# A change to a kernel

A Trainium2 kernel in raw Bass. Each change is traced through the code before it is run; then its result is given, and at the end why.

## The inputs

From the reference program:

~~~python
kernel_name = 'mk_vit_tower_d2_tok_img768_r4_566277'
~~~

The reference program's inputs, by name, type and shape:

~~~text
x: float32 [32, 3, 96, 96]
L0_tok_W: float32 [192, 768]
L0_tok_b: float32 [192]
L0_attn_W_q: float32 [192, 192]
L0_attn_W_k: float32 [192, 192]
L0_attn_W_v: float32 [192, 192]
L0_ffn_input_ids: int32 [1, 512]
L0_ffn_gate_w: float32 [192, 8]
L0_ffn_gate_bias: float32 [8]
L0_ffn_w1: float32 [8, 192, 768]
L0_ffn_w2: float32 [8, 768, 192]
L0_ffn_w3: float32 [8, 192, 768]
L0_ffn_w1s: float32 [192, 768]
L0_ffn_w2s: float32 [768, 192]
L0_ffn_w3s: float32 [192, 768]
L1_attn_Wq: float32 [192, 192]
L1_attn_Wk: float32 [192, 192]
L1_attn_Wv: float32 [192, 192]
L1_attn_Wu: float32 [192, 192]
L1_attn_Wg: float32 [36, 192]
L1_attn_Wo: float32 [192, 192]
L1_attn_prior_mu: float32 [1, 1, 12, 16]
L1_attn_prior_log_tau: float32 [1, 1, 12, 1]
L1_ffn_shared_gate: float32 [192, 384]
L1_ffn_shared_up: float32 [192, 384]
L1_ffn_shared_down: float32 [384, 192]
L1_ffn_routed_gate: float32 [3, 192, 384]
L1_ffn_routed_up: float32 [3, 192, 384]
L1_ffn_routed_down: float32 [3, 384, 192]
L1_ffn_router_w: float32 [192, 3]
L1_ffn_routing_bias: float32 [3]
~~~

## The kernel

This version passes the check below. Parts that the changes do not touch are left out, as marked.

~~~python
from contextlib import ExitStack
import concourse.bass as bass
from concourse import mybir
F32 = mybir.dt.float32
F32R = mybir.dt.float32r
I32 = mybir.dt.int32
ALU = mybir.AluOpType
ACT = mybir.ActivationFunctionType
AX = mybir.AxisListType
IMAGES, CHANNELS, SIDE, PATCH = 32, 3, 96, 16
SEQ = (SIDE // PATCH) ** 2
TOK = IMAGES * SEQ
D = 192
P = 128
TILES = TOK // P
CH = 3
CHW = TOK // CH
PATCH_K = CHANNELS * PATCH * PATCH // P
GI = 3
GW = GI * SEQ
GROUPS = -(-IMAGES // GI)
XW = GROUPS * GW
BATCHES = [(0, 4), (4, 8), (8, GROUPS)]
HALF = D // 2
HEADS = 12
HD = D // HEADS
QKVG = 4 * D + 2 * HEADS
L1H = QKVG // 2 // 2 * 2
SLOT = 64
E0, F0 = 8, 768
E1, F1 = 3, 384
E1P = 4
PICKS = 2
WT = 256
WORKS = (PICKS * TOK - E0) // WT + E0
# ... lines 36 to 41 stand in the diff
LN_BANKS = (((5, 6), (7, 0), (1, 2)), ((4, 5), (6, 7), (4, 5)), ((0, 1), (6, 7), (0, 1)), ((3, 4), (0, 1), (7, 4)))
ZW = 1536
C_ID = 0
C_MASK = C_ID + P
C_TRI = C_MASK + GW
C_COS = C_TRI + GW
C_SIN = C_COS + HD
C_T = C_SIN + HD
C_RT = C_T + 1
C_NRT = C_RT + 1
C_LOW = C_NRT + 1
C_BEFORE = C_LOW + E0 * E0
C_ONE = C_BEFORE + P
C_FULL = C_ONE + P
C_WORK = C_FULL + FULL
NCONST = C_WORK + WORKS
R_TOKB = 0
R_GB = R_TOKB + D
R_RB = R_GB + E0
R_MU = R_RB + E1P
R_TAU = R_MU + D
NROWS = R_TAU + HEADS
PAIRS = [(g, min(g + 2, GROUPS)) for g in range(0, GROUPS, 2)]
CHAIN = [("us", 0), ("us", 1), ("st", 0), ("us", 2), ("et", 0), ("us", 3), ("cum", 0), ("st", 1), ("us", 4),
         ("et", 1), ("us", 5), ("cum", 1), ("st", 2), ("et", 2), ("cum", 2)]
CHAIN_AT = (0, 0, 0, 1, 2, 3, 4, 5, 7, 8, 10)
CHAIN_IN = ((10,), (11,), (12,), (), (13,), (14,))
CHAIN_BANK = [6 + i % 2 if i < CHAIN_AT[-1] else 7 for i in range(len(CHAIN))]
BATCH_OF = [b for b, (g0, g1) in enumerate(BATCHES) for _ in range(g0, g1)]
OUT_ORDER = [(k, n) for c in range(CH) for k, n in [("t", g) for g in range(*BATCHES[c])] +
             [("f", t) for t in range(3 * c, 3 * c + 3)]]
OUT_BANKS = [7] * 7 + [(5, 6, 7)[i % 3] for i in range(7)] + [(6, 5)[i % 2] for i in range(6)]
OUTPUT = [(k, n, OUT_BANKS[i], next((OUT_ORDER[j] for j in range(i - 1, -1, -1) if OUT_BANKS[j] == OUT_BANKS[i]),
                                    None)) for i, (k, n) in enumerate(OUT_ORDER)]
OUT_AT = {7: (0, 1, 2), 8: (3, 4, 5), 9: (6,)}
class Moe:
    def __init__(self, experts, width):
        self.works = experts + 1
        self.width = width
        self.fc = width // P
        self.cols = 4 * width + self.fc * D
        self.pieces = 4 + 2
MOE0, MOE1 = Moe(E0, F0), Moe(E1, F1)
class Steps:
    def __init__(self, eng, sem):
        self.eng, self.sem, self.n = eng, sem, 0
    def step(self, ins):
        ins.then_inc(self.sem, 1)
        self.n += 1
    def settle(self):
        self.eng.wait_ge(self.sem, self.n)
    def link(self, ins):
        self.step(ins)
        self.settle()
def tower(nc, patches, tokw, consts, rows, wa, l1w, wo, moe0w, moe0d, moe1w, xs, ys, out):
    with ExitStack() as ctx:
        def sb(name, shape, dt=F32, scope=ctx):
            return scope.enter_context(nc.sbuf_tensor(name, shape, dt))
        def sem(name):
            return ctx.enter_context(nc.semaphore(name))
        bank = [ctx.enter_context(nc.psum_tensor(f"bank{i}", [P, 512], F32)) for i in range(8)]
        H = sb("H", [P, TILES, D])
        Y = sb("Y", [P, TILES, 256])
        with ExitStack() as s:
            X = sb("X", [P, 4 * XW], F32R, s)
        XB = sb("XB", [P, 4 * XW])
        X01h, X01l, X2h, X2l = (X[:, i * XW:(i + 1) * XW] for i in range(4))
        const = sb("const", [P, NCONST])
        row = sb("row", [P, NROWS])
        WAh = sb("WAh", [P, NWA], F32R)
        WAl = sb("WAl", [P, NWA], F32R)
        WA2 = sb("WA2", [P, NWA], F32R)
        with ExitStack() as s:
            L1w = sb("L1w", [P, 3 * QKVG], F32R, s)
        OT = sb("OT", [HALF, 2, XW])
        L1h, L1l, L12 = (L1w[:, i * QKVG:(i + 1) * QKVG] for i in range(3))
        wo_sb = sb("wo_sb", [HALF, 2, D])
        stat = sb("stat", [P, TILES, 6])
        mv = sb("mv", [P, TILES, 2])
        ve = sb("ve", [P, TILES])
# ... lines 122 to 229 left out
        moe_sems = [{k: sem(f"moe{m}_{k}") for k in names} for m, names in enumerate((
# ... lines 231 to 233 left out
        (l1_proj, l1_out, l1_chain, l1_read, l1_s, l1_ex, l1_eg, l1_tau, l1_zero) = (
            sem("l1_" + s) for s in ("proj", "out", "chain", "read", "s", "ex", "eg", "tau", "zero"))
        (l1_ra, l1_rb, l1_rope, l1_sq, l1_n2, l1_nr, l1_ck, l1_qw, l1_kw, l1_T, l1_Tc, l1_A, l1_Am, l1_O, l1_Oc) = (
# ... lines 237 to 241 left out
        def terms(weights, wcols, xcols):
            wh, wl, w2 = weights
            return [(X01h[:, xcols], wh[wcols]), (X01h[:, xcols], wl[wcols]), (X01l[:, xcols], wh[wcols]),
# ... lines 245 to 255 left out
        def _(sp):
# ... lines 257 to 317 left out
        def moe_pe(pe, m, W, A, S, n, odd, first, after=None):
# ... lines 319 to 387 left out
        def moe_weights_pool(pool, m, W, S, n, odd, pieces=None):
# ... lines 389 to 394 left out
        def moe_act(act, m, W, A, S, L, n, odd, first, last, n_pairs, after=None):
# ... lines 396 to 437 left out
        def moe_dve(dve, m, A, S, n, odd, first, weight, before, after=None):
# ... lines 439 to 459 left out
        def e_operands(n, c, w, cols):
            ws = [w["h"][cols], w["l"][cols], w["h"][cols], w["t"][cols], w["t"][cols]]
            if c is not None:
                xc = slice(c * CHW, (c + 1) * CHW)
                xpart = [X01h[:, xc], X01h[:, xc], X01l[:, xc], X2h[:, xc], X2l[:, xc]]
# ... lines 465 to 567 left out
        def e_dve(dve, q, qpar, width, freed, rows, before, between={}):
# ... lines 569 to 600 left out
        def _(pe):
# ... lines 602 to 626 left out
            wa3 = (WAh, WAl, WA2)
# ... lines 628 to 692 left out
            pe.wait_ge(r_sel, 1)
            nc.tensor.matmul(bank[7][:, 0:(TILES + 1) * E0], const[:, C_ONE:C_ONE + P], selsum[:], start=True,
                             stop=False)
            nc.tensor.matmul(bank[7][:, 0:TILES * E0], const[:, C_BEFORE:C_BEFORE + P], sel[:], start=False,
                             stop=True).then_inc(r_pos, 1)
            e_gate_up(pe, 1, 0, 0, 1, range(2, FC0))
            e_down(pe, 0, 0, 0, 0, True, 16)
            e_gate_up(pe, 2, 0, 0, 2)
            e_down(pe, 1, 1, 0, 0, True, 16)
            e_down(pe, 2, 0, 0, 0, True, 16)
            e_rows(pe, 1, 1, 32)
            def e_pe(n, par, x_loaded, w2_loaded, last=False):
                e_gate_up(pe, n + 2, n, par, None)
                if not last:
                    e_rows(pe, n + 1, 1 - par, x_loaded)
                if w2_loaded is not None:
                    e_down(pe, n + 1, 1 - par, n - 1, 1 - par, False, w2_loaded)
            e_pe(1, 1, 32, None)
            e_pe(2, 0, 64, 16)
            e_pe(3, 1, 64, 32)
            e_pe(4, 0, 96, 32)
            with pe.Fori(0, (WORKS - 6) // 2, 1) as i:
                e_pe(i * 2 + 5, 1, i * 32 + 96, i * 16 + 48)
                e_pe(i * 2 + 6, 0, i * 32 + 128, i * 16 + 48)
            e_pe(WORKS - 1, 1, 16 * WORKS, 8 * WORKS)
            e_pe(WORKS, 0, None, 8 * WORKS, last=True)
            e_down(pe, WORKS + 2, 0, WORKS, 0, False, 8 * WORKS + 16)
            transposes(2, 0)
            pe.wait_ge(split_lo, 4)
            l13 = (L1h, L1l, L12)
            def chain(i):
                kind, j = CHAIN[i]
                b = CHAIN_BANK[i]
                if i >= 2:
                    pe.wait_ge(l1_read, i - 1 if i < CHAIN_AT[-1] else i)
                if kind == "us":
                    g0, g1 = PAIRS[j]
                    pe.wait_ge(l1_out, 2 * g1)
                    for g in range(g0, g1):
                        last = nc.tensor.matmul(bank[b][0:GW, (g - g0) * D:(g - g0 + 1) * D], tri,
                                                QK[:, g, 2 * D:3 * D], start=True, stop=True)
                    last.then_inc(l1_chain, 1)
                    return
                g0, g1 = BATCHES[j]
                if kind == "st":
                    pe.wait_ge(l1_s, -(-g1 // 2))
                elif kind == "et":
                    pe.wait_ge(l1_ex, j + 1)
                else:
                    pe.wait_ge(l1_read, CHAIN.index(("et", j)) + 1)
                for g in range(g0, g1):
                    k = g - g0
                    if kind == "st":
                        last = nc.tensor.transpose(bank[b][0:HEADS, k * GW:(k + 1) * GW],
                                                   ES[:, g, HEADS:2 * HEADS], ident[0:GW, 0:GW])
                    elif kind == "et":
                        last = nc.tensor.transpose(bank[b][0:GW, k * HEADS:(k + 1) * HEADS],
                                                   sT[:, g * GW:(g + 1) * GW], ident[0:HEADS, 0:HEADS])
                    else:
                        last = nc.tensor.matmul(bank[b][0:GW, k * 2 * HEADS:(k + 1) * 2 * HEADS], tri, ES[:, g, :],
                                                start=True, stop=True)
                last.then_inc(l1_chain, 1)
            link = 0
            for g in range(GROUPS):
                if g == 3:
                    transposes(2, 1)
                elif g == 5:
                    pe.wait_ge(l1_out, 8)
                    transposes(2, 2)
                pe.wait_ge(ln_lo, 12 + 2 * -(-min((g + 1) * GW, TOK) // CHW) if g != 6 else 18)
                if g >= 3:
                    pe.wait_ge(l1_out, 2 * (g - 3) + 2)
                for half in range(2):
                    for i, (x, w) in enumerate(terms(l13, wcols2(half * L1H, (half + 1) * L1H),
                                                     slice(g * GW, (g + 1) * GW))):
                        last = nc.tensor.matmul(bank[(2 * g + half) % 6][0:GW, 0:L1H], x, w, start=(i == 0),
                                                stop=(i == 4))
                last.then_inc(l1_proj, 1)
                while link < CHAIN_AT[g]:
                    chain(link)
# ... lines 773 to 782 stand in the diff
                        (qw, kw)[i // 6][par][:, g % 2, 2 * (i % 6):2 * (i % 6) + 2, :].rearrange(
                            "p a b -> p (a b)"), ident[0:GW, 0:GW])
                    if i % 4 == 3:
                        last.then_inc(l1_T, 1)
            def head_A(g):
                pe.wait_ge(l1_Tc, 6 * g + 6)
                for p in range(6):
                    if g and p % 2 == 0:
                        pe.wait_ge(l1_Am, 3 * (g - 1) + p // 2 + 1)
                    last = nc.tensor.matmul(bank[3 + p // 2][0:GW, (p % 2) * 2 * GW:(p % 2 + 1) * 2 * GW],
                                            kT1[g % 2][:, p, :], qT1[g % 2][:, p, :, :].rearrange("p c q -> p (c q)"),
                                            start=True, stop=True)
                    if p % 2:
                        last.then_inc(l1_A, 1)
            def head_O(g):
                if g:
                    pe.wait_ge(l1_Oc, g)
                else:
                    pe.wait_ge(l1_read, CHAIN_AT[-1])
                for h in range(HEADS):
                    if h % 4 == 0:
                        pe.wait_ge(l1_Am, 3 * g + h // 4 + 1)
                    last = nc.tensor.matmul(bank[6][0:GW, h * HD:(h + 1) * HD], AT[g % 2][:, h, :],
                                            QK[:, g, 3 * D + h * HD:3 * D + (h + 1) * HD], start=True, stop=True)
                last.then_inc(l1_O, 1)
            def head_out(i):
                kind, n, b, used = OUTPUT[i]
                if i == 0:
                    pe.wait_ge(l1_read, len(CHAIN))
                if used is not None:
                    pe.wait_ge({"t": l1_oTc, "f": l1_h}[used[0]], used[1] + 1)
                if kind == "t":
                    pe.wait_ge(l1_on, BATCH_OF[n] + 1)
                    for half in range(2):
                        last = nc.tensor.transpose(bank[b][0:HALF, half * GW:(half + 1) * GW],
                                                   QK[:, n, 2 * D + half * HALF:2 * D + (half + 1) * HALF],
                                                   ident[0:GW, 0:GW])
                    last.then_inc(l1_oT, 1)
                else:
                    if n == 0:
                        pe.wait_ge(ld_wo, 16)
                    pe.wait_ge(l1_oTc, -(-(n + 1) * P // GW))
                    for half in range(2):
                        last = nc.tensor.matmul(bank[b][:, 0:D], OT[:, half, n * P:(n + 1) * P], wo_sb[:, half, :],
                                                start=(half == 0), stop=(half == 1))
                    last.then_inc(l1_f, 1)
            pe.wait_ge(l1_out, 2 * GROUPS)
            head_T(0)
            for g in range(GROUPS):
                outs = OUT_AT.get(g, ())
                if g + 1 < GROUPS:
                    head_T(g + 1)
                for i in outs[0:1]:
                    head_out(i)
                head_A(g)
                for i in outs[1:2]:
                    head_out(i)
                if g:
                    head_O(g - 1)
                for i in outs[2:3]:
                    head_out(i)
                for i in CHAIN_IN[g] if g < len(CHAIN_IN) else ():
                    chain(i)
            head_O(GROUPS - 1)
            transposes(3, 0)
            head_out(7)
            pe.wait_ge(l1_Oc, GROUPS)
            for i in range(8, 14):
                head_out(i)
            transposes(3, 1)
            for i in range(14, 20):
                head_out(i)
            def router1():
                transposes(3, 2)
                pe.wait_ge(ln_lo, 24)
                router(3 * D + E0, E1P, rt1_z)
            pe.wait_ge(ln_lo, 22)
            for n in range(MOE1.works):
                down = moe_pe(pe, MOE1, W1, A1, S1, n, n % 2, n == 0, router1 if n == 0 else None)
            down(E1, E1 % 2, 2)
        @block.scalar
        def _(act):
# ... lines 865 to 868 left out
            def high(k, c):
                act.wait_ge(ln_xt, 3 * k + c + 1)
                cols = slice(c * CHW, (c + 1) * CHW)
                for x, b in zip((X01h, X2h), LN_BANKS[k][c]):
# ... lines 873 to 880 left out
            for s, (wh, w2, n) in enumerate(((WAh, WA2, NWA), (L1h, L12, QKVG))):
# ... lines 882 to 965 left out
            def head_copies(g):
# ... lines 967 to 973 left out
                for c in range(2):
                    ps = slice(64 * c, 64 * c + 64)
                    nc.scalar.activation(q[ps, 0:4, c, :], src[ps], ACT.Copy).then_inc(l1_Tc, 1)
                act.wait_ge(l1_T, 3 * g + 2)
                src = bank[1][:, 0:4 * GW].rearrange("p (i q) -> p i q", q=GW)
                for c in range(2):
                    ps = slice(64 * c, 64 * c + 64)
                    nc.scalar.activation(q[ps, 4:6, c, :], src[ps, 0:2], ACT.Copy).then_inc(l1_Tc, 1)
                nc.scalar.activation(k[:, 0:2, :], src[:, 2:4], ACT.Copy).then_inc(l1_Tc, 1)
                act.wait_ge(l1_T, 3 * g + 3)
                src = bank[2][:, 0:4 * GW].rearrange("p (i q) -> p i q", q=GW)
                nc.scalar.activation(k[:, 2:6, :], src, ACT.Copy).then_inc(l1_Tc, 1)
# ... lines 986 to 996 left out
            def out_copies(steps):
                for i in steps:
                    kind, g, b, _ = OUTPUT[i]
# ... lines 1000 to 1063 left out
        def _(pool):
            nc.gpsimd.memset(zero[:], 0.0).then_inc(zero_set, 1)
            for x in (X01h, X01l, X2h, X2l):
                nc.gpsimd.memset(x[:, TOK:XW].bitcast(F32), 0.0).then_inc(pads, 1)
            for s, (st, wh, wl, w2, n) in enumerate(((0, WAh, WAl, WA2, NWA), (1, L1h, L1l, L12, QKVG))):
# ... lines 1069 to 1170 left out
        def _(dve):
# ... lines 1172 to 1190 left out
            def low(k, c):
                cols = slice(c * CHW, (c + 1) * CHW)
                for i, (xl, xh) in enumerate(((X01l, X01h), (X2l, X2h))):
# ... lines 1194 to 1518 left out
            def add_outputs(steps):
                for i in steps:
                    kind, t, b, _ = OUTPUT[i]
# ... lines 1522 to 1650 left out
~~~

## The check

Each version is built for the chip and then run in the instruction-level simulator with its race detector on. The run must end, and the outputs must be finite and agree with the reference within bounds. A version can fail by a data race, a semaphore race, a deadlock, NaN or inf, wrong values, a read of memory that it has not written, or a refusal by the build. The simulator fills memory that was never written with NaN and refuses most reads of bytes that still belong to an earlier tile.

## Change 1, to the kernel above

~~~diff
--- before.py
+++ after.py
@@ -36,6 +36,7 @@
 SLOTS = WORKS * WT
 FULL = -(-TOK // WT)
 LIMIT = 10.0
+FILL = 8
 SILU_LIMIT = 9.999546021312976
 NWA = 3 * D + E0 + E1P
 EPS = 1e-5
@@ -773,10 +774,13 @@
                     link += 1
             def head_T(g):
                 j, par = g // 2, g // 2 % 2
+                if g:
+                    pe.wait_ge(l1_Tc, 6 * g)
+                if g % 2 == 0:
+                    for _ in range(FILL):
+                        nc.tensor.matmul(bank[0][:, 0:512], WAh[:, 0:P], WAl[:, 0:512], start=True, stop=True)
                 pe.wait_ge(l1_qw, j + 1)
                 pe.wait_ge(l1_kw, j + 1)
-                if g:
-                    pe.wait_ge(l1_Tc, 6 * g)
                 for i in range(12):
                     last = nc.tensor.transpose(
                         bank[i // 4][:, (i % 4) * GW:(i % 4 + 1) * GW],
~~~

### Trace

1. The diff, hunk by hunk.
 - Hunk 1 adds `FILL = 8`, a Python constant beside `LIMIT`.
 - Hunk 2, in `head_T(g)`, moves `pe.wait_ge(l1_Tc, 6 * g)` ahead of the `l1_qw` and `l1_kw` waits. For even g it adds eight matmuls into `bank[0][:, 0:512]`, with `WAh[:, 0:P]` stationary and `WAl[:, 0:512]` moving. They carry no increment.

2. Name and trips. `FILL` does not collide with `FULL = -(-TOK // WT)` = 1152/256, rounded up to 5. `GROUPS` is 32/3 rounded up, 11, so even g are 0, 2, 4, 6, 8, 10: 48 extra matmuls.

3. Are the operands legal? `NWA = 3 * D + E0 + E1P` = 576+8+4 = 588, so columns 0:128 and 0:512 lie inside the tensors. Both are F32R over 128 partitions. The output is 128 x 512 F32, 2048 bytes, exactly one bank, which the Trainium skill's PSUM page gives as the limit of one matmul. Stationary 128 wide and moving 512 are both in range.

4. Are the weights written and still alive? `WAh` and `WAl` are allocated without the scope argument, so they live in `ctx`; of the printed tensors only `X` and `L1w` are released, and their space goes to `XB` and `OT`. `wa3 = (WAh, WAl, WA2)` feeds the first layer's products on this same PE queue, long before `head_T`, and `terms` pairs `wh` and `wl` with the 128-partition `X01h`. The printed ACT and Pool loops over `(WAh, WA2, NWA)` and `(0, WAh, WAl, WA2, NWA)` stand at the head of their streams. `router(3 * D + E0, E1P, rt1_z)` follows the heads and is offset by the 3*D + E0 columns of that layout, which fits these tensors being kept to the end. Bodies left out cannot be inspected; no printed line rewrites them.

5. Is bank 0 free at g = 0, now that the fill precedes `l1_qw`? Projections use `bank[(2 * g + half) % 6]`: group 9 gives 18 % 6 = 0, group 10 gives banks 2 and 3. Group 9 half 0 is thus the last projection in bank 0. `pe.wait_ge(l1_out, 2 * GROUPS)`, 22, stands before `head_T(0)`. Two increments per group make that every evacuation; the same semaphore licenses reuse of a bank three groups later through `2 * (g - 3) + 2`. Normalisation transposes of k = 2, c = 2 also use banks 0 and 1, but `ln_lo` 18 precedes group 6's write to bank 0. The `l1_qw` wait was not needed for the bank.

6. Is it free at g = 2? The new first wait asks `l1_Tc` 12. Each `head_copies` adds 6: two from the `q[ps, 0:4, c, :]` loop, two from `q[ps, 4:6, c, :]`, one from `k[:, 0:2, :]`, one from `k[:, 2:6, :]`. Twelve therefore means groups 0 and 1 are fully copied, the bank 0 reads included. At g = 6 it is 36, at g = 10 it is 60; both cover group g-1. Had the wait stayed below, the fill would have met those reads; the move is what closes this.

7. Other users of bank 0 while heads run: `head_A` writes `bank[3 + p // 2]`, 3 to 5; `head_O` bank 6; `OUT_BANKS` holds 5, 6, 7; chain entries from index 10 use bank 7. `transposes(3, 1)` takes banks 0 and 1 only after the last `head_T`.

8. Fill against the transposes that follow. Both are on PE, and matmuls complete in program order, per the Trainium skill's TensorE page. The real transposes then cover columns 0:432, which is all the copies read (`4 * GW` = 432). Could the transposes add onto the fill? At g = 0 columns 0:396 already carried bits from projections, so they overwrite already. ACT cannot look early: it waits on `l1_T`, raised only after i = 3.

9. Could the reordered waits hang? PE issues nothing that signals between the three waits, and the fill signals nothing. The set of values required before the first transpose is unchanged, and so is every increment PE has made by then. No cycle arises, and no semaphore gains a second meaning.

10. Weighing: no fault was met. The riskiest access is the fill into bank 0 at even g > 0 against ACT's copies of group g-1, closed by the moved `pe.wait_ge(l1_Tc, 6 * g)`; at g = 0 the `l1_out` wait of 22 closes it. The remaining doubt is an unprinted rewrite of `WAh` or `WAl`. Forecast: the check is passed.

Verdict before the run: it passes the check (chance of passing: 94 in 100).

### Result

The version passed the check. It also gave the right result on a Trainium2 chip.

## Why change 1 passed

A near version failed with a data race:

~~~text
RaceCondition: Single-core race (core 0)
READ(X) without proper synchronization with prior op WRITE(XB) which is Pool instruction #122, but this READ is only synchronized with Pool instructions through #118.
Prior Instruction I-4725 :  PL Memset wait:S[l1_rope]>=2 out=[dt.float32@XB_set+108:[[4752, 64], [216, 12], [1, 108]]] mode=Const constant=0  update:S[l1_zero]++1
Current Instruction I-2168 :  PE Matmult wait:S[l1_out]>=22 out=[dt.float32@bank0_set:[[512, 128], [1, 512]]] in=[dt.float32r@X_set:[[4752, 128], [1, 512]], dt.float32r@WAh_set:[[588, 128], [1, 128]]] start_tensor_calc=True stop_tensor_calc=True tile_size=(128, 128) tile_position=(0, 0) 
~~~

From that version to this one:

~~~diff
--- before.py
+++ after.py
@@ -779,5 +779,5 @@
                 if g % 2 == 0:
                     for _ in range(FILL):
-                        nc.tensor.matmul(bank[0][:, 0:512], WAh[:, 0:P], X01h[:, 0:512], start=True, stop=True)
+                        nc.tensor.matmul(bank[0][:, 0:512], WAh[:, 0:P], WAl[:, 0:512], start=True, stop=True)
                 pe.wait_ge(l1_qw, j + 1)
                 pe.wait_ge(l1_kw, j + 1)
~~~

The easiest place to break was the fill's SBUF operands. `X = sb("X", [P, 4 * XW], F32R, s)` sits in an inner scope that closes before `XB = sb("XB", [P, 4 * XW])`, so `XB` may be given the bytes of `X`, and the message treats them as one area. By the time of the heads Pool is already clearing parts of it. `WAh` and `WAl` use the default `ctx` scope, so the scopes free nothing of theirs for a later tensor.

The near version differs only in the moving operand, `X01h[:, 0:512]` instead of `WAl[:, 0:512]`. Its message pairs a PE Matmult reading columns 0:512 of `X_set` with Pool memset I-4725, which writes twelve blocks of 108 columns of `XB_set`, one every 216 columns from column 108, on 64 partitions. The matmul carries `S[l1_out]>=22`, which places it at `head_T(0)`. It was ordered with Pool only through #118, while the memset is #122. The rule, from the message, is that such a read needs proper synchronization with the write.

The destination is closed separately: `pe.wait_ge(l1_out, 2 * GROUPS)` before `head_T(0)`, and the moved `pe.wait_ge(l1_Tc, 6 * g)` for later even g. Leaving that wait below the fill was not run.

The trace in hindsight. The forecast was right. Step 4 decided it: `WAh` and `WAl` live in `ctx`, and of the printed tensors only `X` and `L1w` give up their space. Steps 5 and 6 closed bank 0, and their counts hold: 22 for `l1_out`; 12, 36 and 60 for `l1_Tc`.

Step 8 argues from bits on columns 0:396, which leaves columns 396:432 at g = 0 unargued. Its claim that the copies read only 432 columns of bank 0, and its `l1_T` order for that bank, rest on left-out lines; the printed `4 * GW` views are of banks 1 and 2. Step 4's absence of a later write to the weights, and its reading of `router`, also rest on left-out bodies. The passing run settles these doubts for the simulator, and the chip run gave the right result.

To carry over. When filler matmuls are added late in a kernel, check each operand's allocation scope for a later tensor placed on the same bytes and order against its writers, then check that the destination bank's last readers are waited for ahead of the filler.
